# A change to a kernel

A Trainium2 kernel in raw Bass. Each change is traced through the code before it is run; then its result is given, and at the end why.

## The inputs

The reference program's inputs, by name, type and shape:

~~~text
x: float32 [16, 512, 256]
adj: float32 [16, 512, 512]
L0_gnn_W: float32 [256, 256]
L0_gnn_b: float32 [256]
L1_gnn_W1: float32 [256, 256]
L1_gnn_b1: float32 [256]
L1_gnn_W2: float32 [256, 256]
L1_gnn_b2: float32 [256]
L1_gnn_W3: float32 [256, 256]
L1_gnn_b3: float32 [256]
~~~

## The kernel

This version passes the check below.

~~~python
from contextlib import ExitStack
import concourse.bass as bass
from concourse import mybir
ALU = mybir.AluOpType
ACT = mybir.ActivationFunctionType
F32 = mybir.dt.float32
F32R = mybir.dt.float32r
P = 128
RING = 3
DMA = 16
EPS = 1e-5
ONES = 2
H_ROW = 320
WARM = 18
SEAM = 64
def build(nc, xT, x, adjT, adj, w0, w1, w2, w3, b0, b1, b2, b3, out):
    NB = x.shape[0]
    T = x.shape[2]
    F = x.shape[3]
    KF = F // P
    N = T * P
    TURNS = (NB - 1) // RING
    assert NB == TURNS * RING + 1
    with ExitStack() as ctx:
        def sb(name, shape, dt):
            return ctx.enter_context(nc.sbuf_tensor(name, shape, dt))
        def sem(name):
            return ctx.enter_context(nc.semaphore(name))
        xT_raw = sb("xT_raw", [P, T, F], F32)
        x_raw = sb("x_raw", [P, T, F], F32)
        adj_raw = sb("adj_raw", [P, T, N], F32)
        adj_rows = sb("adj_rows", [P, T, N], F32)
        w_raw = sb("w_raw", [P, 4, KF, F], F32)
        b0_all = sb("b0_all", [P, F], F32)
        b3_all = sb("b3_all", [P, F], F32)
        b1_col = sb("b1_col", [P, KF], F32)
        b2_col = sb("b2_col", [P, KF], F32)
        zeros = sb("zeros", [P, F], F32R)
        eps_col = sb("eps_col", [P, 1], F32)
        sqrt_eps = sb("sqrt_eps", [P, 1], F32)
        def pair(name, shape):
            return sb(name + "_hi", shape, F32R), sb(name + "_lo", shape, F32R)
        adj_hi, adj_lo = pair("adj", [P, RING, T, N])
        x1_hi, x1_lo = pair("x1", [P, T, F])
        s2_hi, s2_lo = pair("s2", [P, T, F])
        xT_hi, xT_lo = pair("xT", [P, T, F])
        x2_hi, x2_lo = pair("x2", [P, KF, N])
        x3_hi, x3_lo = pair("x3", [P, KF, N])
        inv_rows = sb("inv_rows", [P, T], F32)
        std1 = sb("std1", [P, T], F32)
        w_hi, w_lo = pair("w", [P, 4, KF, F])
        g_hi, g_lo = pair("g", [P, KF, N])
        s3_hi, s3_lo = pair("s3", [P, T, F])
        h_hi, h_lo = pair("h", [P, T, H_ROW])
        xb = sb("xb", [P, T, F], F32)
        v1 = sb("v1", [P, T, F], F32)
        x1 = sb("x1", [P, T, F], F32)
        x1b = sb("x1b", [P, RING, T, F], F32)
        v2 = sb("v2", [P, T, F], F32)
        y = sb("y", [P, T, F], F32)
        rows = sb("rows", [P, T], F32)
        stats1 = sb("stats1", [P, T, 6], F32)
        stats2 = sb("stats2", [P, T, 6], F32)
        moments1 = sb("moments1", [P, T, 2], F32)
        moments2 = sb("moments2", [P, T, 2], F32)
        std2 = sb("std2", [P, T], F32)
        rstd1 = sb("rstd1", [P, T], F32)
        rstd2 = sb("rstd2", [P, T], F32)
        bank_b = [ctx.enter_context(nc.psum_tensor(f"bank_b{j}", [P, 512], F32)) for j in range(T)]
        bank_a = [ctx.enter_context(nc.psum_tensor(f"bank_a{j}", [P, 512], F32)) for j in range(T)]
        w_loaded = [sem(f"w{n}_loaded") for n in range(4)]
        b_loaded = [sem(f"b{n}_loaded") for n in range(4)]
        xT0_loaded = [sem(f"xT0_half{n}_loaded") for n in range(2)]
        xT_loaded = sem("xT_loaded")
        x_loaded = sem("x_loaded")
        adj_loaded = [sem(f"adj_half{n}_loaded") for n in range(2)]
        adj1_loaded = [sem(f"adj1_half{n}_loaded") for n in range(2)]
        adj0_even_split = sem("adj0_even_split")
        x1_loaded = sem("x1_loaded")
        rows_loaded = sem("rows_loaded")
        rows_ready = sem("rows_ready")
        inv_rows_ready = sem("inv_rows_ready")
        stored = sem("stored")
        eps_set = sem("eps_set")
        zeros_set = sem("zeros_set")
        ones_set = sem("ones_set")
        w_hi_ready = sem("w_hi_ready")
        w_split = sem("w_split")
        w0_hi_ready = sem("w0_hi_ready")
        w0_split = sem("w0_split")
        xT_hi_ready = sem("xT_hi_ready")
        xT_split = sem("xT_split")
        adj_hi_ready = sem("adj_hi_ready")
        adj_split = sem("adj_split")
        xb_ready = sem("xb_ready")
        p0_done = sem("p0_done")
        p1_done = sem("p1_done")
        p2_done = sem("p2_done")
        p3_done = sem("p3_done")
        p4_done = sem("p4_done")
        p5_done = sem("p5_done")
        p6_done = sem("p6_done")
        p7_done = sem("p7_done")
        h_hi_ready = sem("h_hi_ready")
        h_split = sem("h_split")
        inv_ready = sem("inv_ready")
        v1_ready = sem("v1_ready")
        stats1_ready = sem("stats1_ready")
        moments1_ready = sem("moments1_ready")
        std1_ready = sem("std1_ready")
        rstd1_ready = sem("rstd1_ready")
        x1_ready = sem("x1_ready")
        x1b_ready = sem("x1b_ready")
        x1_hi_ready = sem("x1_hi_ready")
        x1_split = sem("x1_split")
        g_hi_ready = sem("g_hi_ready")
        g_split = sem("g_split")
        x2_hi_ready = sem("x2_hi_ready")
        x2_split = sem("x2_split")
        s2_hi_ready = sem("s2_hi_ready")
        s2_split = sem("s2_split")
        x3_hi_ready = sem("x3_hi_ready")
        x3_split = sem("x3_split")
        s3_hi_ready = sem("s3_hi_ready")
        s3_split = sem("s3_split")
        v2_ready = sem("v2_ready")
        stats2_ready = sem("stats2_ready")
        moments2_ready = sem("moments2_ready")
        std2_ready = sem("std2_ready")
        rstd2_ready = sem("rstd2_ready")
        y_ready = sem("y_ready")
        def at(batch, per, n):
            turn, r = batch
            return turn * (RING * per) + (r * per + n)
        def out_of(batch):
            return v1 if batch is LAST else y
        def before(batch, n=1):
            return batch[0], batch[1] - n
        def slot(batch):
            return batch[1] % RING
        FIRST, LAST = (0, 0), (TURNS - 1, RING)
        second = before(FIRST, -1)
        def three_passes(pe, acc, st, mv, start, stop):
            pe.matmul(acc, st[0], mv[0], start=start, stop=False)
            pe.matmul(acc, st[0], mv[1], start=False, stop=False)
            return pe.matmul(acc, st[1], mv[0], start=False, stop=stop)
        adj1_raw = adj_rows
        xT1_raw, x1_raw = y, v2
        s3_last_hi, s3_last_lo = h_hi[:, :, 0:F], h_lo[:, :, 0:F]
        block = ctx.enter_context(nc.Block())
        @block.sync
        def _(sp):
            sp.sem_inc(stored, DMA)
            def half_of(half, n):
                return slice(half * n // 2, (half + 1) * n // 2)
            sp.sem_inc(rows_ready, 2 * T)
            sp.dma_start(w_raw[:, 0, :, :], w0).then_inc(w_loaded[0], DMA)
            for half in range(2):
                tiles = half_of(half, T)
                sp.dma_start(xT_raw[:, tiles, :], xT[0, :, tiles, :]).then_inc(xT0_loaded[half], DMA)
            sp.wait_ge(adj_loaded[1], DMA)
            sp.dma_start(xT1_raw[:, :, :], xT[1]).then_inc(xT_loaded, DMA)
            for half in range(2):
                tiles = half_of(half, T)
                sp.dma_start(adj1_raw[:, tiles, :], adjT[1, :, tiles, :]).then_inc(adj1_loaded[half], DMA)
            sp.dma_start(w_raw[:, 1, :, :], w1).then_inc(w_loaded[1], DMA)
            sp.dma_start(x1_raw[:, :, :], x[1]).then_inc(x1_loaded, DMA)
            sp.dma_start(w_raw[:, 2, :, :], w2).then_inc(w_loaded[2], DMA)
            sp.dma_start(b1_col[:, :], b1).then_inc(b_loaded[1], DMA)
            sp.dma_start(b2_col[:, :], b2).then_inc(b_loaded[2], DMA)
            sp.dma_start(b3_all[:, :], b3.partition_broadcast(P)).then_inc(b_loaded[3], DMA)
            sp.dma_start(w_raw[:, 3, :, :], w3).then_inc(w_loaded[3], DMA)
            def load(i):
                for half in range(2):
                    tiles = half_of(half, T)
                    sp.wait_ge(adj_split, i * T + ((half + 1) * T // 2 - T))
                    sp.dma_start(adj_raw[:, tiles, :], adjT[i, :, tiles, :]).then_inc(adj_loaded[half], DMA)
                sp.wait_ge(xT_split, i * 2)
                sp.dma_start(xT_raw[:, :, :], xT[i]).then_inc(xT_loaded, DMA)
                sp.wait_ge(xb_ready, i * T)
                sp.dma_start(x_raw[:, :, :], x[i]).then_inc(x_loaded, DMA)
                sp.wait_ge(rows_ready, i * T)
                sp.dma_start(adj_rows[:, :, :], adj[i]).then_inc(rows_loaded, DMA)
            with sp.Fori(2, NB) as i:
                load(i)
                sp.wait_ge(y_ready, (i - 1) * T)
                sp.dma_start(out[i - 2], y[:, :, :]).then_inc(stored, DMA)
            sp.wait_ge(y_ready, (NB - 1) * T)
            sp.dma_start(out[NB - 2], y[:, :, :]).then_inc(stored, DMA)
            for j in range(T):
                sp.wait_ge(y_ready, (NB - 1) * T + j + 1)
                sp.dma_start(out[NB - 1, :, j, :], out_of(LAST)[:, j, :]).then_inc(stored, DMA)
            sp.wait_ge(stored, (1 + NB - 1 + T) * DMA)
        @block.tensor
        def _(pe):
            def xw_product(done, bank, st, n, ready):
                for j in range(T):
                    ready(j)
                    for k in range(KF):
                        mm = three_passes(pe, bank[j][:, 0:F], (st[0](k, j), st[1](k, j)),
                                          (w_hi[:, n, k, :], w_lo[:, n, k, :]), k == 0, k == KF - 1)
                    mm.then_inc(done, 1)
            def columns(t):
                return lambda k, j: t[:, k, j * P:(j + 1) * P]
            def seam(bank):
                pe.matmul(bank[:, 0:SEAM], zeros[:, 0:P], zeros[:, 0:SEAM], start=True, stop=True)
            def features(t):
                return lambda k, j: t[:, j, k * P:(k + 1) * P]
            def p0(nxt, reader, read, banks=bank_b):
                def ready(j):
                    if j % (T // 2) == 0:
                        pe.wait_ge(xT_split, at(nxt, 2, j // (T // 2) + 1))
                    if reader is not None:
                        pe.wait_ge(reader, at(read, T, j + 1))
                xw_product(p0_done, banks, (features(xT_hi), features(xT_lo)), 0, ready)
            def warm_up():
                pe.wait_ge(zeros_set, 1)
                for _ in range(WARM):
                    pe.matmul(bank_a[T - 1][:, 0:F], zeros[:, 0:P], zeros[:, :], start=True, stop=True)
            def p0_first():
                for j in range(T):
                    half = j // (T // 2)
                    pe.wait_ge(xT_hi_ready, half + 1)
                    for k in range(KF):
                        pe.matmul(bank_b[j][:, 0:F], features(xT_hi)(k, j), w_hi[:, 0, k, :], start=k == 0, stop=False)
                    pe.wait_ge(w0_split, 1)
                    for k in range(KF):
                        pe.matmul(bank_b[j][:, 0:F], features(xT_hi)(k, j), w_lo[:, 0, k, :], start=False, stop=False)
                    pe.wait_ge(xT_split, half + 1)
                    for k in range(KF):
                        mm = pe.matmul(bank_b[j][:, 0:F], features(xT_lo)(k, j), w_hi[:, 0, k, :],
                                       start=False, stop=k == KF - 1)
                    mm.then_inc(p0_done, 1)
            def p1_first(tiles):
                for k in range(T):
                    pe.wait_ge(h_split, max(k + 1, len(tiles)))
                    if k % 2 == 0:
                        pe.wait_ge(adj0_even_split, k // 2 + 1)
                    else:
                        pe.wait_ge(adj_split, k + 1)
                    for j in tiles:
                        cols = slice(j * P, (j + 1) * P)
                        mm = three_passes(pe, bank_b[j][:, 0:F + ONES],
                                          (adj_hi[:, 0, k, cols], adj_lo[:, 0, k, cols]),
                                          (h_hi[:, k, 0:F + ONES], h_lo[:, k, 0:F + ONES]), k == 0, k == T - 1)
                        if k == T - 1:
                            mm.then_inc(p1_done, 1)
            def p2_first():
                for k in range(T):
                    pe.wait_ge(x1_split, k + 1)
                    for f in range(KF):
                        cols = slice(f * P, (f + 1) * P)
                        mm = three_passes(pe, bank_a[2 + f][:, :], (x1_hi[:, k, cols], x1_lo[:, k, cols]),
                                          (adj_hi[:, 0, k, :], adj_lo[:, 0, k, :]), k == 0, k == T - 1)
                        if k == T - 1:
                            mm.then_inc(p2_done, 1)
            def p1(new, tiles=range(T)):
                pe.wait_ge(h_split, at(new, T, T))
                pe.wait_ge(adj_split, at(new, T, T))
                s = slot(new)
                width = F + ONES if new is second else F
                for j in tiles:
                    if new is second:
                        pe.wait_ge(v1_ready, j + 1)
                    cols = slice(j * P, (j + 1) * P)
                    for k in range(T):
                        mm = three_passes(pe, bank_b[j][:, 0:width],
                                          (adj_hi[:, s, k, cols], adj_lo[:, s, k, cols]),
                                          (h_hi[:, k, 0:width], h_lo[:, k, 0:width]), k == 0, k == T - 1)
                    mm.then_inc(p1_done, 1)
            def adj_product_T(batch, done, banks, st, split):
                s = slot(batch)
                for f in range(KF):
                    cols = slice(f * P, (f + 1) * P)
                    for k in range(T):
                        if f == 0:
                            pe.wait_ge(split, at(batch, T, k + 1))
                        mm = three_passes(pe, banks[f][:, :], (st[0][:, k, cols], st[1][:, k, cols]),
                                          (adj_hi[:, s, k, :], adj_lo[:, s, k, :]), k == 0, k == T - 1)
                    mm.then_inc(done, 1)
            def p2(new):
                adj_product_T(new, p2_done, bank_a[2:4], (x1_hi, x1_lo), x1_split)
            def p3(new):
                pe.wait_ge(g_split, at(new, KF, KF))
                for f in range(KF):
                    cols = slice(f * P, (f + 1) * P)
                    for k in range(KF):
                        mm = three_passes(pe, bank_a[f][:, :], (w_hi[:, 1, k, cols], w_lo[:, 1, k, cols]),
                                          (g_hi[:, k, :], g_lo[:, k, :]), k == 0, k == KF - 1)
                    mm.then_inc(p3_done, 1)
            def p4(old):
                pe.wait_ge(x2_split, at(old, KF, KF))
                xw_product(p4_done, bank_a, (columns(x2_hi), columns(x2_lo)), 2, lambda j: None)
            def p5(old):
                adj_product_T(old, p5_done, bank_a[0:2], (s2_hi, s2_lo), s2_split)
            def p6(old, reader, read):
                def ready(j):
                    pe.wait_ge(reader, at(read, T, j + 1))
                    if j == 0:
                        seam(bank_b[0])
                pe.wait_ge(x3_split, at(old, KF, KF))
                xw_product(p6_done, bank_b, (columns(x3_hi), columns(x3_lo)), 3, ready)
            def p6_last(old):
                for k in range(KF):
                    pe.wait_ge(x3_split, at(LAST, KF, k + 1))
                    for j in range(T):
                        cols = slice(j * P, (j + 1) * P)
                        if k == 0 and j < T // 2:
                            pe.wait_ge(v2_ready, at(old, T, j + 1))
                        mm = three_passes(pe, bank_b[j][:, 0:F], (x3_hi[:, k, cols], x3_lo[:, k, cols]),
                                          (w_hi[:, 3, k, :], w_lo[:, 3, k, :]), k == 0, k == KF - 1)
                        if k == KF - 1:
                            mm.then_inc(p6_done, 1)
            def p7(old, tiles=range(T), banks=bank_b):
                pe.wait_ge(s3_split, at(old, T, T))
                hi, lo = (s3_last_hi, s3_last_lo) if old is LAST else (s3_hi, s3_lo)
                s = slot(old)
                for j in tiles:
                    cols = slice(j * P, (j + 1) * P)
                    for k in range(T):
                        mm = three_passes(pe, banks[j][:, 0:F],
                                          (adj_hi[:, s, k, cols], adj_lo[:, s, k, cols]),
                                          (hi[:, k, :], lo[:, k, :]), k == 0, k == T - 1)
                    mm.then_inc(p7_done, 1)
            def step(new):
                old, nxt = before(new), before(new, -1)
                p5(old)
                p2(new)
                p6(old, v1_ready, new)
                p3(new)
                p7(old)
                p0(nxt, v2_ready, old)
                p4(new)
                p1(nxt)
            warm_up()
            pe.wait_ge(w0_hi_ready, 1)
            p0_first()
            pe.wait_ge(ones_set, 2 * T)
            p1_first(range(0, T // 2))
            p1_first(range(T // 2, T))
            p0(second, None, None, bank_a)
            p1(second, range(0, 1))
            p2_first()
            p1(second, range(1, 2))
            pe.wait_ge(w_split, 1)
            p3(FIRST)
            p1(second, range(2, 3))
            pe.wait_ge(w_split, 3)
            p4(FIRST)
            p1(second, range(3, T))
            with pe.Fori(0, TURNS - 1) as turn:
                for r in range(1, RING + 1):
                    step((turn, r))
            for r in range(1, RING):
                step((TURNS - 1, r))
            old = before(LAST)
            p5(old)
            p2(LAST)
            p6(old, v1_ready, LAST)
            p3(LAST)
            p7(old, range(0, 2))
            p4(LAST)
            p5(LAST)
            p7(old, range(2, 3), bank_a)
            p6_last(old)
            p7(old, range(3, T), bank_a)
            p7(LAST)
        @block.scalar
        def _(act):
            def copy_hi(dst, src):
                return act.activation(dst, src, ACT.Copy)
            def split_w(n):
                act.wait_ge(w_loaded[n], DMA)
                copy_hi(w_hi[:, n, :, :], w_raw[:, n, :, :]).then_inc(w_hi_ready, 1)
            def split_xT(nxt, half):
                tiles = slice(half * T // 2, (half + 1) * T // 2)
                if nxt is FIRST:
                    act.wait_ge(xT0_loaded[half], DMA)
                else:
                    act.wait_ge(xT_loaded, at(nxt, DMA, 0))
                    act.wait_ge(p0_done, at(nxt, T, 0))
                raw = xT1_raw if nxt is second else xT_raw
                copy_hi(xT_hi[:, tiles, :], raw[:, tiles, :]).then_inc(xT_hi_ready, 1)
            def split_adj(nxt, k):
                if k % (T // 2) == 0:
                    if nxt is FIRST:
                        act.wait_ge(adj_loaded[k // (T // 2)], DMA)
                    elif nxt is second:
                        act.wait_ge(adj1_loaded[k // (T // 2)], DMA)
                    else:
                        act.wait_ge(adj_loaded[k // (T // 2)], at(nxt, DMA, 0))
                raw = adj1_raw if nxt is second else adj_raw
                copy_hi(adj_hi[:, slot(nxt), k, :], raw[:, k, :]).then_inc(adj_hi_ready, 1)
            def row_sum(nxt, j):
                if j == 0:
                    act.wait_ge(rows_loaded, at(nxt, DMA, -DMA))
                act.activation(adj_rows[:, j, :], adj_rows[:, j, :], ACT.Copy,
                               accum_out=rows[:, j:j + 1]).then_inc(rows_ready, 1)
            def h(new, banks=bank_b, tiles=range(T)):
                for j in tiles:
                    act.wait_ge(p0_done, at(new, T, j + 1))
                    copy_hi(h_hi[:, j, 0:F], banks[j][:, 0:F]).then_inc(h_hi_ready, 1)
            def s2(old):
                for j in range(T):
                    act.wait_ge(p4_done, at(old, T, j + 1))
                    copy_hi(s2_hi[:, j, :], bank_a[j][:, 0:F]).then_inc(s2_hi_ready, 1)
            def s3(old):
                hi = s3_last_hi if old is LAST else s3_hi
                for j in range(T):
                    act.wait_ge(p6_done, at(old, T, j + 1))
                    copy_hi(hi[:, j, :], bank_b[j][:, 0:F]).then_inc(s3_hi_ready, 1)
            def std_1(new, j):
                act.wait_ge(moments1_ready, at(new, T, j + 1))
                act.activation(std1[:, j:j + 1], moments1[:, j, 1:2], ACT.Sqrt,
                               bias=eps_col[:, :]).then_inc(std1_ready, 1)
            def x1_split_hi(new, j):
                act.wait_ge(x1_ready, at(new, T, j + 1))
                copy_hi(x1_hi[:, j, :], x1[:, j, :]).then_inc(x1_hi_ready, 1)
            def norm1(new, ahead, turns=range(T + 1)):
                for j in turns:
                    if j < T:
                        std_1(new, j)
                    if j >= 1:
                        x1_split_hi(new, j - 1)
                        if ahead is not None:
                            split_adj(ahead, j - 1)
            def g(new, f):
                act.wait_ge(p2_done, at(new, KF, f + 1))
                copy_hi(g_hi[:, f, :], bank_a[2 + f][:, :]).then_inc(g_hi_ready, 1)
            def relu_split(done, batch, f, bias, hi, ready):
                act.wait_ge(done, at(batch, KF, f + 1))
                act.activation(hi[:, f, :], bank_a[f][:, :], ACT.Relu, bias=bias[:, f:f + 1])
                act.activation(bank_a[f][:, :], bank_a[f][:, :], ACT.Relu,
                               bias=bias[:, f:f + 1]).then_inc(ready, 1)
            def x2(new, f):
                if f == 0 and new is not FIRST:
                    act.wait_ge(x3_split, at(before(new), KF, KF))
                relu_split(p3_done, new, f, b1_col, x2_hi, x2_hi_ready)
            def x3(old, f):
                if f == 0:
                    act.wait_ge(x2_split, at(old, KF, KF))
                relu_split(p5_done, old, f, b2_col, x3_hi, x3_hi_ready)
            def norm2(old, tiles=range(T), nxt=None):
                for j in tiles:
                    act.wait_ge(moments2_ready, at(old, T, j + 1))
                    act.activation(std2[:, j:j + 1], moments2[:, j, 1:2], ACT.Sqrt,
                                   bias=eps_col[:, :]).then_inc(std2_ready, 1)
                    if nxt is not None:
                        row_sum(nxt, j)
            def step(new, last=False, ahead=True):
                old, nxt = before(new), before(new, -1)
                x3(old, 0)
                x3(old, 1)
                g(new, 0)
                if not last:
                    split_xT(nxt, 0)
                    split_xT(nxt, 1)
                g(new, 1)
                s3(old)
                x2(new, 0)
                x2(new, 1)
                if not last:
                    norm2(old, nxt=nxt)
                    h(nxt)
                    s2(new)
                    norm1(nxt, before(new, -2) if ahead else None)
            act.wait_ge(eps_set, 1)
            act.activation(sqrt_eps[:, :], eps_col[:, :], ACT.Sqrt)
            for half in range(2):
                tiles = slice(half * T // 2, (half + 1) * T // 2)
                act.dma_start(adj_raw[:, tiles, :], adjT[0, :, tiles, :]).then_inc(adj_loaded[half], DMA)
            act.dma_start(x_raw[:, :, :], x[0]).then_inc(x_loaded, DMA)
            act.dma_start(b0_all[:, :], b0.partition_broadcast(P)).then_inc(b_loaded[0], DMA)
            split_xT(FIRST, 0)
            split_xT(FIRST, 1)
            split_adj(FIRST, 0)
            h(FIRST, tiles=range(0, 1))
            split_adj(FIRST, 1)
            h(FIRST, tiles=range(1, 3))
            split_adj(FIRST, 2)
            h(FIRST, tiles=range(3, T))
            split_adj(FIRST, 3)
            split_xT(second, 0)
            split_xT(second, 1)
            norm1(FIRST, None, range(0, 1))
            for k in range(T):
                split_adj(second, k)
            norm1(FIRST, None, range(1, 2))
            h(second, bank_a)
            norm1(FIRST, None, range(2, 3))
            split_w(1)
            norm1(FIRST, None, range(3, T + 1))
            norm1(second, None, range(0, 1))
            g(FIRST, 0)
            g(FIRST, 1)
            split_w(2)
            split_w(3)
            act.wait_ge(b_loaded[1], DMA)
            act.wait_ge(b_loaded[2], DMA)
            x2(FIRST, 0)
            x2(FIRST, 1)
            third = before(second, -1)
            norm1(second, third, range(1, 2))
            s2(FIRST)
            norm1(second, third, range(2, T + 1))
            with act.Fori(0, TURNS - 1) as turn:
                for r in range(1, RING + 1):
                    step((turn, r))
            for r in range(1, RING + 1):
                step((TURNS - 1, r), last=r == RING, ahead=r < RING - 1)
            norm2(before(LAST), range(0, 2))
            s2(LAST)
            x3(LAST, 0)
            x3(LAST, 1)
            norm2(before(LAST), range(2, 3))
            s3(LAST)
            norm2(before(LAST), range(3, T))
            norm2(LAST)
        @block.vector
        def _(dve):
            def sub_hi(lo, full, hi):
                return dve.tensor_tensor(lo, full, hi.bitcast(F32), ALU.subtract)
            def split_xT(nxt, half):
                tiles = slice(half * T // 2, (half + 1) * T // 2)
                dve.wait_ge(xT_hi_ready, at(nxt, 2, half + 1))
                raw = xT1_raw if nxt is second else xT_raw
                sub_hi(xT_lo[:, tiles, :], raw[:, tiles, :], xT_hi[:, tiles, :]).then_inc(xT_split, 1)
            def split_adj0(k):
                dve.wait_ge(adj_hi_ready, k + 1)
                sub_hi(adj_lo[:, 0, k, :], adj_raw[:, k, :], adj_hi[:, 0, k, :]).then_inc(adj_split, 2)
            def h(new, banks=bank_b, tiles=range(T)):
                for j in tiles:
                    dve.wait_ge(h_hi_ready, at(new, T, j + 1))
                    sub_hi(h_lo[:, j, 0:F], banks[j][:, 0:F], h_hi[:, j, 0:F]).then_inc(h_split, 1)
            def s2(old):
                for j in range(T):
                    dve.wait_ge(s2_hi_ready, at(old, T, j + 1))
                    sub_hi(s2_lo[:, j, :], bank_a[j][:, 0:F], s2_hi[:, j, :]).then_inc(s2_split, 1)
            def s3(old):
                hi, lo = (s3_last_hi, s3_last_lo) if old is LAST else (s3_hi, s3_lo)
                for j in range(T):
                    dve.wait_ge(s3_hi_ready, at(old, T, j + 1))
                    sub_hi(lo[:, j, :], bank_b[j][:, 0:F], hi[:, j, :]).then_inc(s3_split, 1)
            def norm1(new, turns=range(T + 2)):
                from_columns = new is FIRST or new is second
                for j in turns:
                    a, b, c = j, j - 1, j - 2
                    if a == 0 and not from_columns:
                        dve.wait_ge(rows_ready, at(new, T, T))
                        dve.reciprocal(inv_rows[:, :], rows[:, :]).then_inc(inv_rows_ready, 1)
                    if a < T:
                        dve.wait_ge(p1_done, at(new, T, a + 1))
                        if from_columns:
                            dve.reciprocal(inv_rows[:, a:a + 1], bank_b[a][:, F:F + 1]).then_inc(inv_ready, 1)
                    if 0 <= b < T:
                        dve.wait_ge(std1_ready, at(new, T, b + 1))
                        dve.reciprocal(rstd1[:, b:b + 1], std1[:, b:b + 1]).then_inc(rstd1_ready, 1)
                    if a < T:
                        dve.wait_ge(xb_ready, at(new, T, a + 1))
                        if from_columns:
                            dve.wait_ge(inv_ready, at(new, T, a + 1))
                        elif a == 0:
                            dve.wait_ge(inv_rows_ready, at(new, 1, -1))
                        dve.scalar_tensor_tensor(v1[:, a, :], bank_b[a][:, 0:F], inv_rows[:, a:a + 1], xb[:, a, :],
                                                 ALU.mult, ALU.add).then_inc(v1_ready, 1)
                    if 0 <= b < T:
                        if new is not FIRST:
                            dve.wait_ge(x1b_ready, at(new, T, b + 1 - T))
                        dve.wait_ge(rstd1_ready, at(new, T, b + 1))
                        dve.tensor_scalar(x1[:, b, :], v1[:, b, :], moments1[:, b, 0:1], rstd1[:, b:b + 1],
                                          ALU.subtract, ALU.mult).then_inc(x1_ready, 1)
                    if a < T:
                        dve.wait_ge(v1_ready, at(new, T, a + 1))
                        dve.bn_stats(stats1[:, a, :], v1[:, a, :]).then_inc(stats1_ready, 1)
                    if 0 <= c < T:
                        dve.wait_ge(x1_hi_ready, at(new, T, c + 1))
                        sub_hi(x1_lo[:, c, :], x1[:, c, :], x1_hi[:, c, :]).then_inc(x1_split, 1)
                    if a < T:
                        dve.wait_ge(eps_set, 1)
                        dve.wait_ge(stats1_ready, at(new, T, a + 1))
                        dve.bn_aggr(moments1[:, a, :], stats1[:, a, :]).then_inc(moments1_ready, 1)
            def g(new, f):
                dve.wait_ge(g_hi_ready, at(new, KF, f + 1))
                sub_hi(g_lo[:, f, :], bank_a[2 + f][:, :], g_hi[:, f, :]).then_inc(g_split, 1)
            def x2(new, f):
                dve.wait_ge(x2_hi_ready, at(new, KF, f + 1))
                sub_hi(x2_lo[:, f, :], bank_a[f][:, :], x2_hi[:, f, :]).then_inc(x2_split, 1)
            def x3(old, f):
                dve.wait_ge(x3_hi_ready, at(old, KF, f + 1))
                sub_hi(x3_lo[:, f, :], bank_a[f][:, :], x3_hi[:, f, :]).then_inc(x3_split, 1)
            def norm2(old, turns=range(T + 1), banks=bank_b):
                for j in turns:
                    a, b = j, j - 1
                    if a == 0:
                        dve.wait_ge(x1b_ready, at(old, T, T))
                    if a < T:
                        dve.wait_ge(p7_done, at(old, T, a + 1))
                        dve.tensor_tensor(v2[:, a, :], banks[a][:, 0:F], x1b[:, slot(old), a, :],
                                          ALU.add).then_inc(v2_ready, 1)
                    if b >= 0:
                        dve.wait_ge(std2_ready, at(old, T, b + 1))
                        dve.reciprocal(rstd2[:, b:b + 1], std2[:, b:b + 1]).then_inc(rstd2_ready, 1)
                    if a < T:
                        dve.wait_ge(v2_ready, at(old, T, a + 1))
                        dve.bn_stats(stats2[:, a, :], v2[:, a, :]).then_inc(stats2_ready, 1)
                    if b >= 0:
                        if b == 0 and old is not LAST:
                            dve.wait_ge(stored, at(old, DMA, DMA))
                        dve.wait_ge(rstd2_ready, at(old, T, b + 1))
                        dve.tensor_scalar(out_of(old)[:, b, :], v2[:, b, :], moments2[:, b, 0:1], rstd2[:, b:b + 1],
                                          ALU.subtract, ALU.mult).then_inc(y_ready, 1)
                    if a < T:
                        dve.wait_ge(eps_set, 1)
                        dve.wait_ge(stats2_ready, at(old, T, a + 1))
                        dve.bn_aggr(moments2[:, a, :], stats2[:, a, :]).then_inc(moments2_ready, 1)
            def step(new, last=False):
                old, nxt = before(new), before(new, -1)
                x3(old, 0)
                x3(old, 1)
                g(new, 0)
                g(new, 1)
                s3(old)
                x2(new, 0)
                x2(new, 1)
                if not last:
                    norm2(old)
                    h(nxt)
                    s2(new)
                    norm1(nxt)
            dve.memset(zeros[:, :].bitcast(F32), 0.0).then_inc(zeros_set, 1)
            dve.memset(eps_col[:, :], EPS).then_inc(eps_set, 1)
            for j in range(T):
                dve.memset(h_hi[:, j, F:F + ONES].bitcast(F32), 1.0).then_inc(ones_set, 1)
                dve.memset(h_lo[:, j, F:F + ONES].bitcast(F32), 0.0).then_inc(ones_set, 1)
            dve.wait_ge(w_loaded[0], DMA)
            dve.tensor_copy(w_hi[:, 0, :, :], w_raw[:, 0, :, :]).then_inc(w0_hi_ready, 1)
            dve.wait_ge(w0_hi_ready, 1)
            sub_hi(w_lo[:, 0, :, :], w_raw[:, 0, :, :], w_hi[:, 0, :, :]).then_inc(w0_split, 1)
            split_xT(FIRST, 0)
            split_xT(FIRST, 1)
            h(FIRST, tiles=range(0, 2))
            split_adj0(1)
            h(FIRST, tiles=range(2, T))
            split_adj0(3)
            norm1(FIRST, range(0, 1))
            split_xT(second, 0)
            split_xT(second, 1)
            norm1(FIRST, range(1, 2))
            h(second, bank_a)
            norm1(FIRST, range(2, T + 2))
            norm1(second, range(0, 1))
            g(FIRST, 0)
            g(FIRST, 1)
            norm1(second, range(1, 2))
            x2(FIRST, 0)
            x2(FIRST, 1)
            norm1(second, range(2, 3))
            s2(FIRST)
            norm1(second, range(3, T + 2))
            with dve.Fori(0, TURNS - 1) as turn:
                for r in range(1, RING + 1):
                    step((turn, r))
            for r in range(1, RING + 1):
                step((TURNS - 1, r), last=r == RING)
            norm2(before(LAST), range(0, 2))
            s2(LAST)
            x3(LAST, 0)
            x3(LAST, 1)
            norm2(before(LAST), range(2, 3), bank_a)
            s3(LAST)
            norm2(before(LAST), range(3, T + 1), bank_a)
            norm2(LAST)
        @block.gpsimd
        def _(pool):
            def add_b0(batch):
                if batch is FIRST:
                    pool.wait_ge(x_loaded, DMA)
                elif batch is second:
                    pool.wait_ge(x1_loaded, DMA)
                else:
                    pool.wait_ge(x_loaded, at(batch, DMA, 0))
                raw = x1_raw if batch is second else x_raw
                for j in range(T):
                    if batch is not FIRST:
                        pool.wait_ge(v1_ready, at(batch, T, j + 1 - T))
                    pool.tensor_tensor(xb[:, j, :], raw[:, j, :], b0_all[:, :], ALU.add).then_inc(xb_ready, 1)
            def add_b3(batch):
                for j in range(T):
                    pool.wait_ge(x1_ready, at(batch, T, j + 1))
                    pool.tensor_tensor(x1b[:, slot(batch), j, :], x1[:, j, :], b3_all[:, :],
                                       ALU.add).then_inc(x1b_ready, 1)
            def split_w(n):
                pool.wait_ge(w_hi_ready, n)
                pool.tensor_tensor(w_lo[:, n, :, :], w_raw[:, n, :, :], w_hi[:, n, :, :].bitcast(F32),
                                   ALU.subtract).then_inc(w_split, 1)
            def split_adj(nxt):
                s = slot(nxt)
                raw = adj1_raw if nxt is second else adj_raw
                for k in range(T):
                    pool.wait_ge(adj_hi_ready, at(nxt, T, k + 1))
                    pool.tensor_tensor(adj_lo[:, s, k, :], raw[:, k, :], adj_hi[:, s, k, :].bitcast(F32),
                                       ALU.subtract).then_inc(adj_split, 1)
            def split_xT(nxt):
                for half in range(2):
                    tiles = slice(half * T // 2, (half + 1) * T // 2)
                    pool.wait_ge(xT_hi_ready, at(nxt, 2, half + 1))
                    pool.tensor_tensor(xT_lo[:, tiles, :], xT_raw[:, tiles, :], xT_hi[:, tiles, :].bitcast(F32),
                                       ALU.subtract).then_inc(xT_split, 1)
            def step(new):
                nxt = before(new, -1)
                pool.wait_ge(x1_split, at(new, T, T))
                split_adj(nxt)
                split_xT(nxt)
                add_b0(nxt)
                add_b3(new)
            for k in range(0, T, 2):
                pool.wait_ge(adj_hi_ready, k + 1)
                pool.tensor_tensor(adj_lo[:, 0, k, :], adj_raw[:, k, :], adj_hi[:, 0, k, :].bitcast(F32),
                                   ALU.subtract).then_inc(adj0_even_split, 1)
            pool.wait_ge(b_loaded[0], DMA)
            add_b0(FIRST)
            pool.wait_ge(adj_split, T)
            split_adj(second)
            add_b0(second)
            split_w(1)
            pool.wait_ge(b_loaded[3], DMA)
            add_b3(FIRST)
            split_w(2)
            split_w(3)
            pool.wait_ge(xT_split, 2 * 2)
            pool.wait_ge(adj_split, 2 * T)
            with pool.Fori(0, TURNS - 1) as turn:
                for r in range(1, RING + 1):
                    step((turn, r))
            for r in range(1, RING):
                step((TURNS - 1, r))
            add_b3(LAST)
def kernel(**inputs):
    import numpy as np
    import concourse.bacc as bacc
    from concourse.bass_utils import run_bass_kernel_spmd
    x = np.asarray(inputs["x"])
    adj = np.asarray(inputs["adj"])
    NB, N, F = x.shape
    T, KF = N // P, F // P
    arrays = {
        "xT": x.reshape(NB, P, T, KF, P).transpose(0, 4, 2, 3, 1).reshape(NB, P, T, F),
        "x": x.reshape(NB, P, T, F),
        "adjT": adj.reshape(NB, P, T, P, T).transpose(0, 3, 4, 2, 1).reshape(NB, P, T, N),
        "adj": adj.reshape(NB, P, T, N),
    }
    for n, name in enumerate(("L0_gnn_W", "L1_gnn_W1", "L1_gnn_W2", "L1_gnn_W3")):
        arrays[f"w{n}"] = np.asarray(inputs[name]).reshape(KF, P, F).transpose(1, 0, 2)
    arrays["b0"] = np.asarray(inputs["L0_gnn_b"])
    arrays["b1"] = np.asarray(inputs["L1_gnn_b1"]).reshape(KF, P).T
    arrays["b2"] = np.asarray(inputs["L1_gnn_b2"]).reshape(KF, P).T
    arrays["b3"] = np.asarray(inputs["L1_gnn_b3"])
    arrays = {f"in_{k}": np.ascontiguousarray(a) for k, a in arrays.items()}
    nc = bacc.Bacc("TRN2", target_bir_lowering=False, num_devices=1)
    args = [nc.dram_tensor(k, a.shape, mybir.dt.from_np(a.dtype), kind="ExternalInput").ap()
            for k, a in arrays.items()]
    y = nc.dram_tensor("out_y", (NB, P, T, F), F32, kind="ExternalOutput").ap()
    build(nc, *args, y)
    r = run_bass_kernel_spmd(nc, [arrays], core_ids=[0])
    return r.results[0]["out_y"].reshape(NB, N, F)
~~~

## The check

Each version is built for the chip and then run in the instruction-level simulator with its race detector on. The run must end, and the outputs must be finite and agree with the reference within bounds. A version can fail by a data race, a semaphore race, a deadlock, NaN or inf, wrong values, a read of memory that it has not written, or a refusal by the build. The simulator fills memory that was never written with NaN and refuses most reads of bytes that still belong to an earlier tile.

## Change 1, to the kernel above

~~~diff
--- before.py
+++ after.py
@@ -296,8 +296,6 @@
             def p6(old, reader, read):
                 def ready(j):
                     pe.wait_ge(reader, at(read, T, j + 1))
-                    if j == 0:
-                        seam(bank_b[0])
                 pe.wait_ge(x3_split, at(old, KF, KF))
                 xw_product(p6_done, bank_b, (columns(x3_hi), columns(x3_lo)), 3, ready)
             def p6_last(old):
@@ -348,6 +346,8 @@
             pe.wait_ge(w_split, 3)
             p4(FIRST)
             p1(second, range(3, T))
+            pe.wait_ge(s2_split, 1)
+            seam(bank_a[0])
             with pe.Fori(0, TURNS - 1) as turn:
                 for r in range(1, RING + 1):
                     step((turn, r))
~~~

### Trace

1. Hunk by hunk.
   - Hunk 1 removes `if j == 0: seam(bank_b[0])` from `ready` in `p6`. It drops one PE matmul over `bank_b[0][:, 0:64]` with `start=True, stop=True` per `p6` call, and no wait or increment.
   - Hunk 2 adds `pe.wait_ge(s2_split, 1)` and `seam(bank_a[0])` after `p1(second, range(3, T))` and before the PE `Fori`. It touches `s2_split`, `zeros` and `bank_a[0][:, 0:64]`.

2. Does any value in `p6` depend on the removed matmul? For j=0, `xw_product` calls `ready(0)`, then `three_passes` on `bank_b[0][:, 0:F]` with `start` true at k=0. The PSUM page says a `first_mm` matmul clears the written bits of the whole bank over the quadrants it writes, then overwrites its outputs. The output has 128 partitions, so all four quadrants are cleared. The next passes (`start=False`) add onto columns 0:F. The zeros written by the seam were always overwritten, since 64 < F. The result is unchanged.

3. Did the seam cover the columns left by the wider `second` product? `p1(second)` writes F+2 columns, and the seam never touched columns F and F+1. `norm1(second)` reads `bank_b[a][:, F:F + 1]` ahead of `v1[:, a, :]`, and the latter increments `v1_ready`. The `ready` line that remains, `pe.wait_ge(reader, at(read, T, j + 1))`, waits for it: first trip, read=(0,1), j=0 gives 5. DVE also waits `inv_ready` 5 before that `scalar_tensor_tensor`, so the reciprocal has completed. `p6` then reads nothing beyond F.

4. Does removal lose ordering against readers of `bank_b[0]`? Before `p6` at step (0,1), the last reader is DVE `norm1(second)`, closed by `v1_ready` ≥ 5. At step (0,2), read=(0,2) gives 9; at the tail `p6(old, v1_ready, LAST)` waits T*NB-3, the first tile of LAST. The earlier `h` readers, ACT then DVE, lie behind `h_split`, which `p1` waited for. The first matmul of `p6` sits behind precisely the wait the seam sat behind.

5. The new seam writes `bank_a[0]` after `p4(FIRST)`. Readers of that product are ACT `copy_hi(s2_hi[:, 0, :], bank_a[0][:, 0:F])`, incrementing `s2_hi_ready`, and DVE `sub_hi(s2_lo[:, 0, :], ...)`, which waits `s2_hi_ready` ≥ 1 and increments `s2_split` to 1. `pe.wait_ge(s2_split, 1)` therefore follows both. Are older accesses of bank 0 open? `x2(FIRST, 0)` has ACT relu writing it and DVE subtracting from it; `p4(FIRST)` waited `x2_split` ≥ 2. `h(second, bank_a)` precedes these on the DVE queue, and its reads were complete before `h_split` 8, which `p1(second)` awaited. ACT and DVE may be working on `bank_a[1]` to `bank_a[3]` during the seam, which are other banks and do not collide.

6. Is the wait reachable? DVE reaches `s2(FIRST)` after `norm1(second, range(2, 3))`, which needs `p1_done` 7. PE issued tile 2 of `second` before `p4(FIRST)`, so that count arrives without anything behind the new wait. It also needs `std1_ready` 6, which ACT makes in `norm1(second, third, range(1, 2))` before its `s2(FIRST)`. That ACT call also does `split_adj(third, 0)`, whose load waits `adj_split` ≥ 6. This comes from the split of `second` on Pool, with nothing asked of PE beyond the wait. The x1b waits need `add_b3(FIRST)`, also independent. Moreover `p5(FIRST)`, next on PE, opens with `pe.wait_ge(split, at(batch, T, k + 1))` = `s2_split` ≥ 1. The added wait duplicates it, so no cycle is added.

7. Can different increments meet the new wait? Only DVE `s2` increments `s2_split`, in one in-order queue, and nothing clears it.

8. What follows the seam? `p5` starts f=0 on `bank_a[0][:, :]`, 512 columns, with `start=True`, overwriting the zeros. The next `bank_a[0]` reader is `x3(old, 0)` after `p5_done` ≥ 1, so no one reads zeros. On PE, matmuls start and complete in program order by the PSUM page, so the two writes stay ordered.

9. Operands: `zeros` is F32R, written by the DVE memset, and `warm_up` waited `zeros_set` ≥ 1 on this queue. Nothing rewrites it. The shapes, 128×128 against 128×64 into one bank, are those of the former call, with fp32 PSUM output. `seam` is still defined in the same engine function.

10. Weighing: the removed matmul carried no data and no synchronisation. The riskiest new access is the write of `bank_a[0]` beside the s2 split, and `pe.wait_ge(s2_split, 1)` closes it. The forecast is that the version passes.

Verdict before the run: it passes the check (chance of passing: 95 in 100).

### Result

The version passed the check. It also gave the right result on a Trainium2 chip.

## Why change 1 passed

A near version failed with a data race:

~~~text
PsumBankConflict: PSUM bank conflict (core 0): PE WRITE(bank_a0) and the earlier Activation READ(bank_a0) both use PSUM bank 4, partitions 0-31, and nothing orders them: the earlier instruction is Activation instruction #47 and engine PE is only synchronized with Activation instructions through #43.
Prior Instruction I-2093 : ACT Activation wait:S[p4_done]>=1 out=[dt.float32r@s2_hi_set:[[1024, 128], [1, 256]]] in=[dt.float32@bank_a0_set:[[512, 128], [1, 256]], 0, 1, 0] func=ActivationFunctionType.Copy  update:S[s2_hi_ready]++1
[cut]
~~~

From that version to this one:

~~~diff
--- before.py
+++ after.py
@@ -347,4 +347,5 @@
             p4(FIRST)
             p1(second, range(3, T))
+            pe.wait_ge(s2_split, 1)
             seam(bank_a[0])
             with pe.Fori(0, TURNS - 1) as turn:
~~~

Removing `seam(bank_b[0])` is harmless. The first real matmul of `p6` on that bank starts with `k == 0`, so it overwrites. It still stands behind `pe.wait_ge(reader, at(read, T, j + 1))`.

The place that could break is the new `seam(bank_a[0])`. It overwrites columns 0:64 of the `p4(FIRST)` product, which ACT `s2` and then DVE `s2` read from `bank_a[0]`. Program order on PE says nothing about those engines. DVE waits `s2_hi_ready` before its subtraction, and that subtraction increments `s2_split`. One `pe.wait_ge(s2_split, 1)` therefore orders the seam after both reads.

The near version differs only by that line. Its message names the PE write of `bank_a0` against the earlier ACT read waiting `p4_done>=1`, the first `copy_hi` of `s2(FIRST)`. That read is ACT instruction #47, and PE was synchronized only through #43. The waits in `p1(second, range(3, T))` (`h_split` 8, `adj_split` 8, `v1_ready` 4) do not follow that read. The DVE read was likely unordered too, though the message does not name it.

The deciding rule, that two engines on one bank and 32-partition quadrant must be ordered, comes from the message and from the Trainium skill's PSUM page. In the starting kernel the first PE write to `bank_a[0]` after that read was in `p5`, behind its own `s2_split` wait.

The trace in hindsight. The forecast was right. Step 5 decided it: it followed `bank_a[0]` through the ACT copy and the DVE subtraction to `s2_split` 1. Step 6 ruled out a cycle, and its counts hold on recount with T = 4: `p1_done` 7, `std1_ready` 6, `adj_split` 6, and `s2_split` 1 for the first wait of `p5(FIRST)`. The values 5 and 9 for `v1_ready` in steps 3 and 4 also hold. The simulator run settles that the added wait neither hangs nor races there. The separate chip run gave the right result.

To carry over. When a PE matmul is moved onto a PSUM bank whose last product other engines still read, check that PE first waits on a semaphore raised by the last reader, and that this reader itself waits for the earlier one.
